# A change to a kernel

A Trainium2 kernel in raw Bass. Each change is traced through the code before it is run; then its result is given, and at the end why.

## The inputs

From the reference program:

~~~python
kernel_name = 'mk_decoder_preln_d2_seqx_r8_9e7971'
~~~

The reference program's inputs, by name, type and shape:

~~~text
x: float32 [4, 512, 128]
ctx_1024: float32 [4, 77, 128]
L0_attn_qkv_w: float32 [128, 384]
L0_attn_qkv_b: float32 [384]
L0_attn_qn_scale: float32 [8]
L0_attn_qn_bias: float32 [8]
L0_attn_kn_scale: float32 [8]
L0_attn_kn_bias: float32 [8]
L0_attn_ttt_gate: float32 [128, 512]
L0_attn_ttt_val: float32 [128, 512]
L0_attn_ttt_proj: float32 [512, 128]
L0_attn_proj_w: float32 [128, 128]
L0_attn_proj_b: float32 [128]
L0_xattn_Wq: float32 [128, 128]
L0_xattn_bq: float32 [128]
L0_xattn_Wk: float32 [128, 128]
L0_xattn_bk: float32 [128]
L0_xattn_Wv: float32 [128, 128]
L0_xattn_bv: float32 [128]
L0_xattn_Wo: float32 [128, 128]
L0_xattn_bo: float32 [128]
L0_ffn_w_up: float32 [512, 128]
L0_ffn_w_down: float32 [128, 512]
L1_attn_Wc: float32 [1280, 128]
L1_attn_bc: float32 [1280]
L1_attn_Wo: float32 [128, 1024]
L1_attn_bo: float32 [128]
L1_xattn_Wq: float32 [128, 512]
L1_xattn_Wkv: float32 [128, 1024]
L1_xattn_Wout: float32 [512, 128]
L1_xattn_gm: float32 [128]
L1_xattn_bm: float32 [128]
L1_xattn_gl: float32 [128]
L1_xattn_bl: float32 [128]
L1_ffn_Wq: float32 [16, 128, 8]
L1_ffn_Wk: float32 [16, 128, 8]
L1_ffn_Wv: float32 [16, 128, 8]
L1_ffn_gate_W: float32 [128, 8]
L1_ffn_W1: float32 [8, 128, 512]
L1_ffn_b1: float32 [8, 512]
L1_ffn_W2: float32 [8, 512, 128]
L1_ffn_b2: float32 [8, 128]
L1_ffn_ln1_g: float32 [128]
L1_ffn_ln1_b: float32 [128]
L1_ffn_ln2_g: float32 [128]
L1_ffn_ln2_b: float32 [128]
~~~

## The kernel

This version passes the check below. Parts that the changes do not touch are left out, as marked.

~~~python
import numpy as np
import concourse.bass as bass
from concourse import mybir
from contextlib import ExitStack
F32 = mybir.dt.float32
BF16 = mybir.dt.bfloat16
F32R = mybir.dt.float32r
U32 = mybir.dt.uint32
ALU = mybir.AluOpType
ACT = mybir.ActivationFunctionType
AX = mybir.AxisListType
BATCH, SEQ, D = 4, 512, 128
P = 128
QT = SEQ // P
TILES = BATCH * QT
CTX = 77
HEADS, HD = 16, 8
PAIRS = 8
GROUPS, LANE = 4, 32
# ... lines 20 to 23 left out
VD = 64
XH, XD = 8, 64
XK = SEQ + CTX
# ... lines 27 to 30 left out
def decoder_kernel(nc, x, ctx_1024, qkv_w, qkv_b, qn_scale, qn_bias, kn_scale, kn_bias, ttt_gate, ttt_val,
# ... lines 32 to 35 left out
    with stack:
# ... lines 37 to 41 left out
        ident = sb("ident", [P, P])
# ... lines 43 to 83 left out
        OTA = sb("OTA", [P, 4096])
        with nc.sbuf_tensor("QSTACK", [P, PAIRS, SEQ], F32R) as QSTACK:
            pass
        KMA = sb("KMA", [P, 8 * XK])
# ... lines 88 to 90 left out
        PB = sb("PB", [P, 2, XK])
        YN = sb("YN", [P, QT, D])
        Y2 = sb("Y2", [P, QT, D])
        YT = sb("YT", [P, SEQ])
# ... lines 95 to 128 left out
        biasraw = PB[:, :, :].rearrange("p r n -> p (r n)")[:, 0:1024]
# ... lines 130 to 173 left out
        PSUM = stack.enter_context(nc.psum_tensor("PSUM", [P, 8, 512], F32))
        def bank(i, n=512):
            return PSUM[:, i, 0:n]
# ... lines 177 to 209 left out
            prep.append((srcs, dst, rows, after))
        group([vrow[:, :]], V[:, :], NVEC, None)
        group([w0raw[:, i, :] for i in range(4)], W0T[:, :, :])
        group([ttt_tile for ttt_tile in (proj[:, m, :] for m in range(M))], projT)
        group([wcraw[:, i * P:(i + 1) * P] for i in range(0, 4)], WcT[:, 0:512])
        group([wcraw[:, i * P:(i + 1) * P] for i in range(4, 8)], WcT[:, 512:1024])
        group([wcraw[:, i * P:(i + 1) * P] for i in range(8, 10)], WcT[:, 1024:1280])
        group([wo1raw[:, i * P:(i + 1) * P] for i in range(0, 4)], Wo1T[:, 0:4, :])
        group([wo1raw[:, i * P:(i + 1) * P] for i in range(4, 8)], Wo1T[:, 4:8, :])
        group([ctxraw[0:CTX, b, :] for b in range(BATCH)], CT_all[:, :, :], CTX)
        group([ctxn[0:CTX, b, :] for b in range(BATCH)], CN_all[:, :, :], CTX, "ctx")
        group([ternq[:, 0, i * P:(i + 1) * P] for i in range(4)], upT[:, :], P, "tern")
        group([ternq[:, 1, i * P:(i + 1) * P] for i in range(4)], downT[:, :, :], P, "tern")
        NPREP = len(prep)
        NLN = 7
        NTR = 6
        s_zero, s_brow = sem("value_pads_zero"), sem("value_bias_ready")
        s_ctx = sem("context_row_ready")
        s_bT, s_bTs = sem("rows_transposed"), sem("rows_T_ready")
        s_pow, s_powd = sem("square_sums_ready"), sem("roots_ready")
        s_rowdone = sem("row_done")
        (s_scores, s_max, s_exp, s_cmoved, s_turned, s_moved, s_values, s_outs) = (
            sem(w) for w in ("scores_ready", "maxima_ready", "exp_ready", "context_probs_T_ready", "probs_turned",
# ... lines 233 to 242 stand in the diff
                self.row, self.causal, self.opening = row, causal, opening.split()
                self.query_tiles = ((3,), (2, 0), (1,)) if causal else tuple((t,) for t in range(QT))
                self.key_chunks = ((0,), (1,), (2, 3)) if causal else tuple((c,) for c in range(QT))
                self.units = len(self.key_chunks)
            def tiles(self, b, k):
                return b * (4 + 3) * PAIRS + self.row * 4 * PAIRS + k
            def stacks(self, b, s):
                return (2 * b + self.row) * PAIRS + s
            def groups(self, b, v):
                return b * 12 + (8 if self.causal else 0) + v
            def width(self, t):
                return (t + 1) * P if self.causal else SEQ
            def first(self, c):
                return c * P if self.causal else 0
            def probsT(self, s, c):
                if self.causal:
                    col = self.key_column(c)
                    return self.unit_probsT(s, min(c, 2))[:, :, col:col + SEQ - c * P]
                at = (4 * s + c) % 7 * 1024
                return PTA[:, at:at + 1024].rearrange("p (e q) -> p e q", e=2)
            def unit_probsT(self, s, i):
                if not self.causal:
                    return self.probsT(s, i)
                at, w = (s % 3) * 2560 + (0, 1024, 1792)[i], (512, 384, 384)[i]
                return PTA[:, at:at + 2 * w].rearrange("p (e q) -> p e q", e=2)
# ... lines 268 to 279 left out
        def paired_tensor(pe, b, a, value, finish, project_values=None):
            T = nc.tensor
            def pick(i):
                keys, s0 = i % 2 == 0, 2 * (i // 2)
                pe.wait_ge(m_parts, 4 * (2 * b + a.row) + (2 if keys else 4))
                if i >= 2:
                    pe.wait_ge(m_stacked, a.stacks(b, i - 1))
                weights, parts = (PICKK, 2) if keys else (PICKQ, 0)
                shift = 2 if keys else 1
                for j in range(2):
                    at = P * (s0 + j)
                    T.matmul(bank(2 + 2 * (i % 2) + j), weights[:, at + shift:at + shift + P], PARTS[:, parts, :],
                             start=True, stop=False)
                    last = T.matmul(bank(2 + 2 * (i % 2) + j), weights[:, at:at + P], PARTS[:, parts + 1, :],
                                    start=False, stop=True)
                last.then_inc(m_picked, 1)
            def scores(n):
                s, i = n // a.units, n % a.units
                k = a.score_bank(n)
                if a.causal:
                    if i == 0 or n == 5:
                        pe.wait_ge(m_stacked, a.stacks(b, PAIRS if n == 5 else 2 * (s // 2) + 2))
                    if n >= 6:
                        pe.wait_ge(m_exp, a.tiles(b, n - 5))
                    elif n:
                        pe.wait_ge(m_max, a.tiles(b, min(n, 4)))
                else:
                    if i == 0 or n == 6:
                        pe.wait_ge(m_stacked, a.stacks(b, PAIRS if n == 6 else 2 * (s // 2) + 2))
                    if n:
                        pe.wait_ge(m_max, a.tiles(b, n if n < 6 else n - 1))
                for t in a.query_tiles[i]:
                    at, w = a.query_column(t), a.width(t)
                    for e in range(2):
                        rows = slice(64 * e, 64 * e + 64)
                        last = T.matmul(PSUM[:, k + e, at:at + w], QSTACK[rows, s, t * P:(t + 1) * P], KSTACK[rows, s, 0:w],
                                        start=True, stop=not a.causal)
                    if a.causal:
                        for keep, mask in ((ident_bf, causal_bf), (ident_sw, causal_sw)):
                            for e in range(2):
                                rows = slice(64 * e, 64 * e + 64)
                                last = T.matmul(PSUM[:, k + e, at + t * P:at + (t + 1) * P], keep[rows, :], mask[rows, :],
                                                start=False, stop=mask is causal_sw)
                last.then_inc(m_scores, 1)
            def turn_maxima(s):
                if s == 0 and not a.causal:
                    pe.wait_ge(s_d_vs, b * 8 + 8)
                pe.wait_ge(m_split, a.stacks(b, s + 1))
                if s >= 3 and not a.causal:
                    pe.wait_ge(m_inv, b * PAIRS + s - 2)
                elif s >= 1:
                    pe.wait_ge(m_rows, a.stacks(b, s))
# ... lines 332 to 336 left out
                last.then_inc(m_turned, 1)
            def scores_T(s, i):
                k = a.units * s + i
                if i == 0:
                    pe.wait_ge(m_rows, a.stacks(b, s + 1))
                if a.causal:
                    if k == 0:
                        pe.wait_ge(m_stacked, a.stacks(b, PAIRS))
                    elif k + 3 < a.units * PAIRS:
                        pe.wait_ge(m_max, a.tiles(b, k + 4))
                    else:
                        pe.wait_ge(m_exp, a.tiles(b, k - 2))
                elif k >= 1:
                    pe.wait_ge(m_exp, a.tiles(b, k))
                for c in a.key_chunks[i]:
                    at, w = a.key_column(c), SEQ - a.first(c)
                    for e in range(2):
                        rows = slice(64 * e, 64 * e + 64)
                        last = T.matmul(PSUM[:, a.scoresT_bank(k) + e, at:at + w], KSTACK[rows, s, c * P:(c + 1) * P],
                                        QSTACK[rows, s, a.first(c):SEQ], start=True, stop=True)
                last.then_inc(m_scoresT, 1)
            def sum_rows(k, src, start, stop):
                for e in range(2):
                    for t in range(QT):
                        last = T.matmul(PSUM[t * LANE:(t + 1) * LANE, k, 0:P], half_ones[:, 16 - 16 * e:48 - 16 * e],
                                        src(e)[:, t * P:(t + 1) * P], start=start and e == 0, stop=stop and e == 1)
                return last
            def sums(s):
                if s == PAIRS - 1:
                    for c in range(QT):
                        last = sum_rows(0, lambda e: a.probsT(s, c)[:, e, :], c == 0, c == QT - 1)
                else:
# ... lines 369 to 385 stand in the diff
                    scores(n)
            n = {"v": iter(range(8)), "p": iter(range(PAIRS)), "t": iter(range(7)), "x": iter(range(1))}
            for step in a.opening:
                {"v": project_values, "p": pick, "t": tile, "x": turn_maxima}[step](next(n[step]))
            if a.causal:
                for s in range(PAIRS):
                    ahead = 3 * s + 5
                    odd = s % 2 == 1
                    scores_T(s, 0)
                    tile(ahead)
                    if s and not odd:
                        value(s - 1, 1)
                    scores_T(s, 1)
                    tile(ahead + 1)
                    if s and not odd:
                        value(s - 1, 2)
                    if s + 1 < PAIRS:
                        turn_maxima(s + 1)
                    scores_T(s, 2)
                    tile(ahead + 2)
                    if odd:
                        value(s, 0)
                    elif s:
                        value(s - 1, 3)
                for c in range(1, QT):
                    value(PAIRS - 1, c)
                finish(0, 3)
                finish(3, 1)
                return
            for s in range(PAIRS):
                ahead = 4 * s + 7
                scores_T(s, 0)
                tile(ahead)
                if s:
                    value(s - 1, 3)
                scores_T(s, 1)
                tile(ahead + 1)
                value(s, 0)
                if s + 1 < PAIRS:
                    turn_maxima(s + 1)
# ... lines 426 to 433 stand in the diff
                if s:
                    sums(s - 1)
# ... lines 436 to 442 stand in the diff
        def paired_scalar(act, b, a, values=None):
            A = nc.scalar
            def stack_rows(i):
                keys, s0 = i % 2 == 0, 2 * (i // 2)
                act.wait_ge(m_picked, a.stacks(b, i + 1))
                k = 2 + 2 * (i % 2)
                if keys:
                    last = A.activation(KSTACK[:, s0:s0 + 2, :], PSUM[:, k:k + 2, :], ACT.Identity, bias=max_row[:, 0:1])
                else:
                    last = A.activation(QSTACK[:, s0:s0 + 2, :], PSUM[:, k:k + 2, :], ACT.Copy)
                last.then_inc(m_stacked, 1)
            def max_rows(s):
                act.wait_ge(m_turned, a.stacks(b, s + 1))
                for rows in (slice(0, P),) if a.causal else (slice(32, 64), slice(64, 96)):
                    last = A.activation(QSTACK[rows, s, :], PSUM[rows, 7, :], ACT.Copy)
                last.then_inc(m_rows, 1)
            def copy_out(v):
                act.wait_ge(m_values, a.groups(b, v + 1))
                A.activation(OT[:, v, :], bank(6), ACT.Copy).then_inc(m_outs, 1)
            n = {"v": iter(range(8)), "p": iter(range(PAIRS)), "x": iter(range(1))}
            for step in a.opening:
                if step in n:
                    {"v": values, "p": stack_rows, "x": max_rows}[step](next(n[step]))
            for s in range(PAIRS):
                for i in range(a.units):
                    k = a.units * s + i
                    act.wait_ge(m_scoresT, a.tiles(b, k + 1))
# ... lines 470 to 472 left out
                    elif k >= 7:
# ... lines 474 to 476 left out
                        else:
                            act.wait_ge(m_acc01, b * (PAIRS - 1) + s)
                    probs, at = a.unit_probsT(s, i), a.scoresT_bank(k)
                    A.activation(probs, PSUM[:, at:at + 2, 0:probs.shape[2]], ACT.Exp).then_inc(m_exp, 1)
                    if i == 0 and s and not a.causal:
                        copy_out(s - 1)
                    if i == 0 and s >= 3 and s % 2 and a.causal:
                        copy_out((s - 3) // 2)
                    if i == 1 and s + 1 < PAIRS:
                        max_rows(s + 1)
            copy_out(3 if a.causal else PAIRS - 1)
        def paired_vector(dve, b, a, values=None):
            Vv = nc.vector
            def maxima(n):
                s, i = n // a.units, n % a.units
                k = a.score_bank(n)
                dve.wait_ge(m_scores, a.tiles(b, n + 1))
                for t in a.query_tiles[i]:
                    at = a.query_column(t)
                    last = Vv.tensor_reduce(negmax[:, s % 2, t, :], PSUM[:, k:k + 2, at:at + a.width(t)], AX.X, ALU.max,
                                            negate=True)
                last.then_inc(m_max, 1)
            def split_maxima(s):
                parts = maxparts[:, s % 2, :, 32:96].rearrange("p t (e c) -> p t e c", e=2)
                dve.drain()
                Vv.tensor_copy(parts[:, :, :, 0], negmax[:, s % 2, :, :])
                dve.drain()
                Vv.tensor_tensor(parts[:, :, :, 1], negmax[:, s % 2, :, :], parts[:, :, :, 0].bitcast(F32), ALU.subtract)\
                    .then_inc(m_split, 1)
# ... lines 506 to 516 stand in the diff
                    if n % a.units == a.units - 1:
                        split_maxima(n // a.units)
            n = {"v": iter(range(8)), "t": iter(range(7))}
            for step in a.opening:
                if step in n:
                    {"v": values, "t": tile}[step](next(n[step]))
            if a.causal:
                for n in range(5, a.units * PAIRS):
                    tile(n)
# ... lines 526 to 541 stand in the diff
            for s in range(PAIRS - 1):
                pool.wait_ge(m_exp, a.tiles(b, 4 * s + 2))
                if s >= 2:
                    pool.wait_ge(m_sums, b * PAIRS + s - 1)
                total = acc[s % 2].rearrange("p (e q) -> p e q", e=2)
                g.tensor_tensor(total, a.probsT(s, 0), a.probsT(s, 1), ALU.add).then_inc(m_acc01, 1)
                for c in (2, 3):
                    pool.wait_ge(m_exp, a.tiles(b, 4 * s + c + 1))
                    pool.drain()
                    last = g.tensor_tensor(total, total, a.probsT(s, c), ALU.add)
                last.then_inc(m_acc, 1)
            pool.drain()
        def triangles(pool, b, a):
            for s in range(PAIRS):
                for c in range(4):
                    pool.wait_ge(m_exp, a.tiles(b, 3 * s + min(c, 2) + 1))
                    nc.gpsimd.tensor_tensor(tri_turn[:, 4 * s + c:4 * s + c + 1], ones_col[:, :], ones_col[:, :], ALU.mult)
                    block = a.probsT(s, c)[:, :, 0:P]
                    nc.gpsimd.affine_select(out=block, in_=block, compare_op=ALU.is_ge, fill=0.0, base=0,
                                            pattern=[[0, 2], [1, P]], channel_multiplier=-1).then_inc(m_tri, 1)
            pool.drain()
        s_b_k, s_b_v, s_b_q, s_b_ks, s_b_vs, s_b_qs, s_b_km, s_b_o = (sem("x0_" + n) for n in (
            "k", "v", "q", "k_biased", "v_biased", "q_scaled", "k_masked", "out"))
        s_c_u, s_c_g, s_c_r1, s_c_T, s_c_Ts, s_c_o = (sem("ffn_" + n) for n in (
            "up", "gelu", "rms", "turned", "moved", "down"))
        s_d_q, s_d_qb, s_d_v, s_d_vx, s_d_vs, s_d_o = (sem("a1_" + n) for n in (
            "qk", "qk_biased", "v", "v_sloped", "v_ready", "out"))
        s_e_q, s_e_qs, s_e_k, s_e_ks, s_e_v, s_e_vs, s_e_o = (sem("x1_" + n) for n in (
            "q", "q_ready", "k", "k_masked", "v", "v_ready", "out"))
        s_f_q, s_f_qs, s_f_v, s_f_vs, s_f_o, s_f_g, s_f_d, s_f_e, s_f_c, s_f_cT, s_f_cTs, s_f_b2 = (
            sem("f1_" + n) for n in ("qk", "qk_ready", "v", "v_ready", "attn", "gate",
                                     "top_gap", "top_exp", "combine", "combine_turned", "combine_T", "b2"))
        s_f_h, s_f_hs, s_f_dn, s_f_acc = (sem("moe_" + n) for n in ("hidden", "relu", "down", "added"))
        PSF = PSUM[:, :, :].rearrange("p b n -> p (b n)")
        VP = VPA[:, :].rearrange("p (t h c) -> p t h c", t=QT, h=HEADS)
        QS = QXA[:, 0:512]
        Qraw = QXA[:, 512:1024]
        Kraw = QXA[:, 1024:1536]
        KT0 = QXA[:, 1536:2048]
        FT = Kraw
# ... lines 582 to 588 stand in the diff
        lanes = lambda ap: ap.rearrange("p (j g c) -> p j g c", j=4, g=4)
        xsums = rsums[:, :, :].rearrange("p t h -> p (t h)")[:, 0:UNITS]
        PTe = PTA[:, :].rearrange("p (r k q) -> p r k q", r=3, k=5)
        OT = OTA[:, :].rearrange("p (g q) -> p g q", q=SEQ)
        V1 = VA[:, :].rearrange("p (k n) -> p k n", k=QT)
        VX = VA[:, 0:2560].rearrange("p (k n) -> p k n", k=5)
        HC = VA[:, 0:2048].rearrange("p (t n) -> p t n", t=QT)
        HTC = PTA[:, 0:2048].rearrange("p (t n) -> p t n", t=QT)
        HE = PTA[:, 0:4096].rearrange("p (r m n) -> p r m n", r=2, m=M)
        QX = QXA[:, :].rearrange("p (g q) -> p g q", q=SEQ)
        ssq = sb("ssq", [P, 2, QT])
        root = sb("root", [P, 2, QT])
        logit = sb("logit", [P, QT, E])
        top = sb("top", [P, QT, E])
        topi = sb("topi", [P, QT, E], U32)
        topf = logit[:, :, :]
        comb = sb("comb", [P, QT, E])
        comb2 = rsums[:, :, 0:E]
        tw = rsums[:, :, E:E + 4]
        combT = QXA[0:E, 512:1024]
        GM, BM, GL, BL, BQ0, BK0, BCQ, BCK = range(8)
        B1C = 8
        QSC, QBI, KSC, KBI = range(40, 44)
        block = stack.enter_context(nc.Block())
# ... lines 613 to 639 left out
        def _(sp):
            def load(dst, src, s):
                sp.dma_start(dst, src).then_inc(s, 16)
            for i, w in enumerate((x0_Wq, x0_Wk, x0_Wv, x0_Wo)):
                load(w0raw[:, i, :], w, s_w0)
            load(proj, ttt_proj.rearrange("(m p) d -> p m d", p=P), s_w0)
            load(wcraw.rearrange("p (t d) -> p t d", d=D), a1_Wc.rearrange("(t p) d -> p t d", p=P), s_w0)
            load(wo1raw, a1_Wo, s_w0)
            load(ctxraw[0:CTX, :, :], ctx_1024.rearrange("b s d -> s b d"), s_w0)
            load(upraw.rearrange("p (t d) -> p t d", d=D), w_up.rearrange("(t p) d -> p t d", p=P), s_w0)
            load(downraw, w_down, s_w0)
            load(X[:, :, :], x.rearrange("b (t p) d -> p (b t) d", p=P), s_x)
            load(wqkv, qkv_w, s_wt)
            load(gate, ttt_gate, s_wt)
            load(val, ttt_val, s_wt)
            load(pw, proj_w, s_wt)
            load(bqkv, qkv_b.partition_broadcast(P), s_wt)
            load(bproj, proj_b.partition_broadcast(P), s_wt)
            load(kscale8, kn_scale.partition_broadcast(P), s_wt)
            load(kbias8, kn_bias.partition_broadcast(P), s_wt)
            for i, w in enumerate((x0_bv, x0_bo, a1_bo, f1_g1, f1_c1, f1_g2, f1_c2)):
                load(bc[:, i, :], w.partition_broadcast(P), s_wr)
            load(biasraw[96:128, :], a1_bc[256:1280].partition_broadcast(32), s_wr)
            load(Wq1[:, :], x1_Wq, s_wr)
            load(Wkv1[:, :], x1_Wkv, s_wr)
            load(Wout1[:, :, :], x1_Wout.rearrange("(m p) d -> p m d", p=P), s_wr)
            for i, w in enumerate((f1_Wq, f1_Wk, f1_Wv)):
                load(WF[:, i, :, :], w.rearrange("h d f -> d h f"), s_wr)
            load(gateW[:, :], f1_gate, s_wr)
            load(b2r[:, :], f1_b2, s_wr)
            load(W1[:, :, :], f1_W1.rearrange("e d f -> d e f"), s_wr)
            load(W2[:, :, :, :].rearrange("p e m d -> p (e m) d"), f1_W2.rearrange("e (m p) d -> p (e m) d", p=P), s_wr)
            sp.wait_ge(s_const, 1)
            for dst, src in ((ident_sw, ident_bf), (causal_sw, causal_bf)):
# ... lines 674 to 679 stand in the diff
            sp.wait_ge(s_out, 16 * BATCH)
        N_W0, N_WT, N_WR = 16 * 22, 16 * 8, 16 * 18
        @block.gpsimd
        def _(pool):
            g = nc.gpsimd
            g.memset(ident[:, :], 0.0)
            g.memset(ones[:, :], 1.0)
            g.memset(head_mask[:, :], 1.0)
            g.memset(half_mask[:, :], 0.0)
            g.memset(causal_bf[:, :], 0.0)
            g.memset(neg_half[:, :], -0.5)
            g.memset(pos_half[:, :], 0.5)
            g.memset(KM0[:, :, :], 0.0)
            g.memset(lane_max[:, :, :].bitcast(F32), 0.0)
            g.memset(ones_col[:, :], 1.0)
            g.memset(half_ones[:, :], 0.0)
            g.memset(maxparts[:, :, :, :].bitcast(F32), 0.0)
            g.iota(iota_i[:, :], pattern=[[1, E]], base=0, channel_multiplier=0)
            pool.drain()
            g.tensor_copy(iota8[:, :], iota_i[:, :])
            g.memset(half_mask[0:64, 0:1], 1.0)
            g.memset(half_ones[:, 16:32], 1.0)
            pool.drain()
            g.memset(half_mask[64:128, 1:2], 1.0)
            pool.drain()
            g.affine_select(out=ident[:, :], in_=ident[:, :], compare_op=ALU.not_equal, fill=1.0, base=0,
# ... lines 706 to 711 left out
            g.tensor_copy(ident_r[:, :], ident[:, :])
            g.tensor_tensor(max_row[:, 0:1], ident[:, 32:33], ident[:, 33:34], ALU.add)
            g.tensor_tensor(max_row[:, 1:2], ident[:, 64:65], ident[:, 65:66], ALU.add)
# ... lines 715 to 717 left out
            g.tensor_tensor(max_row[:, 1:2], ident[:, 96:97], ident[:, 97:98], ALU.add)
            pool.drain()
            g.tensor_copy(bias_rows[:, :], max_row[:, 1:2].to_broadcast([P, P]))
# ... lines 721 to 723 left out
            g.tensor_copy(ident_bf[:, :], ident[:, :]).then_inc(s_const, 1)
# ... lines 725 to 727 left out
            def chunk(c, more):
# ... lines 729 to 731 left out
                g.tensor_tensor(kraw, qkvs[:, :, 1, :], kscale.unsqueeze(1).to_broadcast([P, QT, D]), ALU.mult)
                pool.drain()
                g.tensor_tensor(Kn[:, bass.ds(c * QT, QT), :], kraw, kbias.unsqueeze(1).to_broadcast([P, QT, D]), ALU.add)\
# ... lines 735 to 762 left out
            for i in range(2):
                for e in range(2):
                    rows = slice(96 * e, 96 * e + LANE)
                    g.affine_select(out=pq[:, :, rows], in_=pq[:, :, rows], compare_op=ALU.not_equal, fill=1.0,
                                    base=1 + 2 * i - LANE * e, pattern=[[-64, PAIRS], [-1, LANE]], channel_multiplier=4)
                    g.affine_select(out=pk[:, :, rows], in_=pk[:, :, rows], compare_op=ALU.not_equal, fill=1.0,
                                    base=2 + i - LANE * e, pattern=[[-64, PAIRS], [-1, LANE]], channel_multiplier=4)
# ... lines 770 to 781 left out
            g.tensor_tensor(biasraw[tail, :], biasraw[tail, :], ident[tail, 97:98].to_broadcast([32, 1024]), ALU.mult)
            g.tensor_tensor(BROW[tail, :], BROW[tail, :].bitcast(F32), ident[tail, 96:97].to_broadcast([32, 1024]), ALU.mult)
# ... lines 784 to 808 left out
        def _(pe):
# ... lines 810 to 814 left out
            for i, (srcs, dst, rows, after) in enumerate(prep):
# ... lines 816 to 821 left out
                for j, s in enumerate(srcs):
                    last = T.transpose(PSUM[:, i % 7, j * rows:(j + 1) * rows], s, ident[0:rows, 0:rows])
# ... lines 824 to 826 left out
            def turn_inputs(c):
                for j in range(QT):
                    pe.wait_ge(n_in.done, c * QT + (j + 1))
                    last = T.transpose(PSUM[:, 0, j * P:(j + 1) * P], YN[:, j, :], ident[:, :])
                last.then_inc(s_yT, 1)
            def chunk(c, more, first=False):
                pe.wait_ge(s_yTs, c + 1)
                for j in range(QT):
                    T.matmul(PSUM[:, 1 + j, 0:384], YT[:, j * P:(j + 1) * P], wqkv, start=True, stop=True)\
# ... lines 836 to 840 left out
                for w in range(2):
                    pe.wait_ge(s_qk, c + 1)
                    for j in range(QT):
                        last = T.transpose(PSUM[:, 5 + w, j * P:(j + 1) * P], qkvs[:, j, w, :], ident[:, :])
# ... lines 845 to 852 left out
            with pe.Fori(0, STEPS) as step:
# ... lines 854 to 861 left out
                for t in range(TILES):
                    n, par = step * TILES + t, t % 2
                    pe.wait_ge(s_h, n + 1)
                    for m in range(M):
                        last = T.transpose(PSUM[:, 2, m * P:(m + 1) * P], hh[par][:, m * P:(m + 1) * P], ident[:, :])
# ... lines 867 to 877 left out
                    T.transpose(PSUM[:, 3, 128:256], dp, ident[:, :]).then_inc(s_dpT, 1)
# ... lines 879 to 884 left out
                for i in range(3):
                    pe.wait_ge(s_x0, step * 3 + i + 1)
                    for m in range(M):
                        last = T.transpose(PSUM[:, 1 + i, m * P:(m + 1) * P], nx[i][:, m * P:(m + 1) * P], ident[:, :])
# ... lines 889 to 968 left out
            def turn_tiles(src, norm=None):
                for j in range(QT):
                    if norm is not None:
                        pe.wait_ge(n_b.done, QT * (norm - 1) + (j + 1))
                    last = T.transpose(PSUM[:, 7, j * P:(j + 1) * P], src[:, j, :], ident[:, :])
# ... lines 974 to 984 left out
            quads = [slice(LANE * g, LANE * (g + 1)) for g in range(GROUPS)]
# ... lines 986 to 1005 left out
            for b in range(BATCH):
# ... lines 1007 to 1011 left out
                def project(dst, n, weights, s):
                    for j in range(QT):
                        for k in range(n):
                            last = T.matmul(PSUM[:, dst, j * P:(j + 1) * P], OT[:, k, j * P:(j + 1) * P], weights[:, k, :],
# ... lines 1016 to 1020 left out
                def lane_maxima(j):
                    for g, rows in enumerate(quads):
                        last = T.matmul(bank(4 - 4 * (j % 2) + g), lane_rows[rows, j:j + 1].to_broadcast([LANE, P]),
# ... lines 1024 to 1038 left out
                for j in range(4):
                    pe.wait_ge(s_x_exp, X0 + b * 4 + max(j + 1, 3))
                    for g in range(GROUPS):
                        last = T.matmul(PSUM[g * LANE:(g + 1) * LANE, 4 + j, :], VP[0:CTX, 0, 4 * g + j, :], PT0[j][:, g, :],
                                        start=True, stop=True)
                    last.then_inc(s_x_v, 1)
                for t in range(QT):
                    for j in range(4):
                        if t == 0:
                            pe.wait_ge(s_x_vs, X0 + b * 4 + j + 1)
                        last = T.transpose(PSUM[:, t, j * P:(j + 1) * P], OT[:, j, t * P:(t + 1) * P], ident[:, :])
                    last.then_inc(s_x_T, 1)
                for t in range(QT):
                    pe.wait_ge(s_x_n, X0 + b * QT + t + 1)
                    last = T.transpose(PSUM[:, 4, t * P:(t + 1) * P], Y2[:, t, :], ident[:, :])
# ... lines 1054 to 1060 left out
                for t in range(QT):
                    T.matmul(bank(t), YT[:, t * P:(t + 1) * P], upT[:, :], start=True, stop=True).then_inc(s_c_u, 1)
                for t in range(QT):
# ... lines 1064 to 1066 left out
                    for m in range(M):
                        last = T.transpose(PSUM[:, 4 + t % 2, m * P:(m + 1) * P], HC[:, t, m * P:(m + 1) * P], ident[:, :])
# ... lines 1069 to 1076 left out
                T.matmul(bank(1), WcT[:, P:2 * P], YT[:, :], start=True, stop=True).then_inc(s_d_q, 1)
                T.matmul(bank(0), WcT[:, 0:P], YT[:, :], start=True, stop=True).then_inc(s_d_q, 1)
                def project_values(n):
                    if n >= 2:
                        pe.wait_ge(s_d_vs, b * 8 + n - 1)
                    T.matmul(bank(6 + n % 2), YT[:, (n // 2) * P:(n // 2 + 1) * P],
# ... lines 1083 to 1085 left out
                def value(s, c):
                    if s == 0 and c == 0:
                        pe.wait_ge(s_d_vs, b * 8 + 8)
                    pe.wait_ge(m_exp, full.tiles(b, 4 * s + c + 1))
                    if c == 0 and s:
                        pe.wait_ge(m_outs, full.groups(b, s))
                    for e in range(2):
                        h = 2 * s + e
                        last = T.matmul(PSUM[e * VD:(e + 1) * VD, 6, :], V1[:, c, h * VD:(h + 1) * VD],
# ... lines 1095 to 1097 left out
                def finish(first, n):
                    if first == 0:
                        pe.wait_ge(m_max, full.tiles(b, 4 * PAIRS))
                    for s in range(first, first + n):
                        pe.wait_ge(m_norm, b * PAIRS + s + 1)
                        for j in range(QT):
                            last = T.matmul(bank(2 + j, D), OT[:, s, j * P:(j + 1) * P], Wo1T[:, s, :],
# ... lines 1105 to 1109 left out
                for p in range(4):
                    T.matmul(bank(p), Wq1[:, p * P:(p + 1) * P], YT[:, :], start=True, stop=True).then_inc(s_e_q, 1)
                for p in range(4):
# ... lines 1113 to 1115 left out
                    T.matmul(bank(kb), Wkv1[:, p * P:(p + 1) * P], YT[:, :], start=True, stop=True)
                    T.matmul(bank(kb + 1, CTX), Wkv1[:, p * P:(p + 1) * P], CN[:, :], start=True, stop=True)\
                        .then_inc(s_e_k, 1)
                for c in range(5):
                    if c < 4:
                        pe.wait_ge(s_e_qs, b * 4 + c + 1)
                        T.matmul(bank(c), YT[:, c * P:(c + 1) * P], Wkv1[:, 512:1024], start=True, stop=True)\
# ... lines 1123 to 1129 left out
                def score(i):
                    h, t, sb_ = i // 4, i % 4, 2 * (i % 2)
                    T.matmul(bank(sb_), QX[:, h // 2, t * P:(t + 1) * P], KM8[:, h, 0:SEQ], start=True, stop=True)
                    return T.matmul(bank(sb_ + 1, CTX), QX[:, h // 2, t * P:(t + 1) * P], KM8[:, h, SEQ:XK],
                                    start=True, stop=True)
                def turn(k):
# ... lines 1136 to 1139 left out
                    for c in range(4):
                        T.transpose(PSUM[:, 4 + k % 2, c * P:(c + 1) * P], PBX[k % 3][:, c * P:(c + 1) * P], ident[:, :])
                    if h and t == 0:
                        pe.wait_ge(s_cmoved, b * 8 + h)
                    T.transpose(PSUM[0:CTX, 7, t * P:(t + 1) * P], PBX[k % 3][:, SEQ:XK], ident[:, :]).then_inc(s_turned, 1)
# ... lines 1145 to 1157 left out
                def spread_inverse(v):
                    pe.wait_ge(s_xi, b * 4 + v + 1)
                    pe.wait_ge(s_outs, b * 4 + v + 1)
                    for t in range(QT):
                        for e in range(2):
                            last = T.matmul(PSUM[e * XD:(e + 1) * XD, 6, t * P:(t + 1) * P],
                                            inv[:, 4 * e + t:4 * e + t + 1].to_broadcast([P, XD]), ident[:, :], start=True, stop=True)
                    last.then_inc(s_xsp, 1)
                def project_pairs(first, n):
                    for v in range(first, first + n):
                        for j in range(QT):
                            last = T.matmul(bank(j, D), OT[:, v, j * P:(j + 1) * P], Wout1[:, v, :], start=(v == 0), stop=(v == 3))
                    if first + n == 4:
                        last.then_inc(s_e_o, 1)
                for i in range(UNITS + 2):
# ... lines 1173 to 1179 left out
                    v, at = divmod(k - XG, XG)
                    if v >= 0:
                        for c in {1: (0, 1), 2: (2, 3), 3: (4,)}.get(at, ()):
                            value(v, c)
                        if at == 5:
# ... lines 1185 to 1194 left out
                for i in (1, 0):
                    T.matmul(bank(i), WF[:, i, :, :].rearrange("p h d -> p (h d)"), YT[:, :], start=True, stop=True)\
                        .then_inc(s_f_q, 1)
                for c in range(QT):
                    last = T.matmul(PSUM[:, 6, c * P:(c + 1) * P], YT[:, c * P:(c + 1) * P],
                                    WF[:, 2, :, :].rearrange("p h d -> p (h d)"), start=True, stop=True)
                last.then_inc(s_f_v, 1)
                def value(s, c):
# ... lines 1203 to 1207 left out
                    for lane in range(4):
                        st_, h = s - 1 + lane // 2, 2 * (s - 1) + lane
                        last = T.matmul(PSUM[lane * LANE:(lane + 1) * LANE, 6, c * P:SEQ], VP[:, c, h, :],
# ... lines 1211 to 1213 left out
                def finish(first, n):
                    if first == 0:
                        pe.wait_ge(m_exp, causal.tiles(b, 3 * PAIRS))
                    for g in range(first, first + n):
                        pe.wait_ge(m_outs, causal.groups(b, g + 1))
                        for j in range(QT):
                            last = T.transpose(PSUM[:, 2 + j, g * P:(g + 1) * P], OT[:, g, j * P:(j + 1) * P], ident[:, :])
# ... lines 1221 to 1224 left out
                for t in range(QT):
                    last = T.matmul(PSUM[:, 6, t * E:(t + 1) * E], YT[:, t * P:(t + 1) * P], gateW[:, :],
                                    start=True, stop=True)
                last.then_inc(s_f_g, 1)
                def up(e):
                    for m in range(M):
                        if e >= 1:
                            pe.wait_ge(s_f_hs, (b * E + e - 1) * M + m + 1)
                        T.matmul(bank(m), W1[:, e, m * P:(m + 1) * P], YT[:, :], start=True, stop=True).then_inc(s_f_h, 1)
# ... lines 1234 to 1245 left out
                for t in range(QT):
                    last = T.transpose(PSUM[0:E, 7, t * P:(t + 1) * P], comb[:, t, :], ident[:, :])
# ... lines 1248 to 1272 left out
        def _(act):
            A = nc.scalar
            def load(dst, src, s):
                act.dma_start(dst, src).then_inc(s, 16)
            for i, w in enumerate((x1_gm, x1_bm, x1_gl, x1_bl, x0_bq, x0_bk)):
                load(vrow[i:i + 1, :], w.rearrange("(o d) -> o d", o=1), s_w0)
            load(vrow[6:8, :], a1_bc[0:256].rearrange("(o d) -> o d", o=2), s_w0)
            load(vrow[8:40, :], f1_b1.rearrange("e (m d) -> (e m) d", d=D), s_w0)
            for i, w in enumerate((qn_scale, qn_bias, kn_scale, kn_bias)):
                load(vrow[40 + i:41 + i, :].rearrange("o (h d) -> o h d", d=HD),
                     w.rearrange("(o d) -> o d", o=1).unsqueeze(1).to_broadcast([1, HEADS, HD]), s_w0)
# ... lines 1284 to 1296 left out
            A.activation(aI, ident[:, :], ACT.Copy, scale=NS_A)
            def copy_inputs(c):
                act.wait_ge(s_yT, c + 1)
                A.activation(YT[:, :], bank(0), ACT.Copy).then_inc(s_yTs, 1)
            def chunk(c, more):
# ... lines 1302 to 1306 left out
                A.activation(QTall[:, bass.ds(c * SEQ, SEQ)], bank(5), ACT.Identity, scale=V[:, QSC:QSC + 1],
                             bias=V[:, QBI:QBI + 1]).then_inc(s_qkTs, 1)
                act.wait_ge(s_qkT, 2 * c + 2)
                A.activation(KTall[:, bass.ds(c * SEQ, SEQ)], bank(6), ACT.Identity, scale=V[:, KSC:KSC + 1],
# ... lines 1311 to 1377 left out
            for b in range(BATCH):
                trs = iter(range(2, NTR + 2))
                def rows_T(scale=None, bias=None):
                    act.wait_ge(s_bT, b * NTR + next(trs))
                    if scale is None:
                        A.activation(YT[:, :], bank(7), ACT.Copy).then_inc(s_bTs, 1)
                    else:
                        A.activation(YT[:, :], bank(7), ACT.Identity, scale=scale, bias=bias).then_inc(s_bTs, 1)
# ... lines 1386 to 1405 left out
                def values(n):
# ... lines 1407 to 1409 left out
                paired_scalar(act, b, full, values)
# ... lines 1411 to 1418 left out
                def exp(i):
# ... lines 1420 to 1422 left out
                    at = 1024 * (i % 2)
                    A.activation(PBX[i % 3][:, 0:XK], PSF[:, at:at + XK], ACT.Exp, bias=nmax[:, 0, i % 3:i % 3 + 1],
# ... lines 1425 to 1434 left out
                for i in range(UNITS + 2):
                    if i < UNITS:
                        exp(i)
# ... lines 1438 to 1470 left out
        def _(dve):
# ... lines 1472 to 1496 left out
            for dst, src in ((kscale, kscale8), (kbias, kbias8)):
                Vv.tensor_copy(dst.rearrange("p (h d) -> p h d", d=HD), src.unsqueeze(1).to_broadcast([P, HEADS, HD]))
            def norm_inputs(c):
                ln_vector(dve, n_in, c + 1, [X[:, bass.ds(c * QT + j, 1), :].rearrange("p o d -> p (o d)") for j in range(QT)],
                          [YN[:, j, :] for j in range(QT)])
            def chunk(c, more, first=False):
# ... lines 1503 to 1508 left out
                for j in range(QT):
                    dve.wait_ge(s_qkv, c * QT + (j + 1))
                    Vv.tensor_tensor(qkvs[:, j, :, :].rearrange("p w d -> p (w d)"), PSUM[:, 1 + j, 0:256], bqkv[:, 0:256], ALU.add)
                    Vv.tensor_tensor(Vn[:, bass.ds(c * QT + j, 1), :].rearrange("p o d -> p (o d)"), PSUM[:, 1 + j, 256:384],
# ... lines 1513 to 1521 left out
                Vv.reciprocal(normw[:, 0:128], normw[:, 128:256])
                dve.drain()
                Vv.tensor_tensor(g3, g3, normw[:, 0:128].unsqueeze(2).to_broadcast([P, P, HD]), ALU.mult).then_inc(s_qk, 1)
# ... lines 1525 to 1530 left out
            with dve.Fori(0, STEPS) as step:
# ... lines 1532 to 1567 left out
                Vv.reciprocal(sm[:, 12:15], sm[:, 8:11])
# ... lines 1569 to 1599 left out
            def add_out(c):
                dve.wait_ge(s_fy, c + 1)
                xs = X[:, c * QT:(c + 1) * QT, :]
                Vv.tensor_tensor(Y2[:, :, :], PSUM[:, 5, :].rearrange("p (t d) -> p t d", d=D),
                                 bproj.unsqueeze(1).to_broadcast([P, QT, D]), ALU.add)
# ... lines 1605 to 1623 left out
            def context_masked(n):
                dve.wait_ge(s_b_ks, n + 1)
                Vv.tensor_tensor(KM0[:, :, 0:CTX], KT0[:, 0:CTX].unsqueeze(1).to_broadcast([P, GROUPS, CTX]),
                                 lane_mask[:, :].unsqueeze(2).to_broadcast([P, GROUPS, CTX]), ALU.mult).then_inc(s_b_km, 1)
# ... lines 1628 to 1645 left out
            Vv.tensor_reduce(rsums[:, 0, 0:4], ident[:, :].rearrange("p (g j c) -> p j g c", g=4, c=2)[:, 0:4, :, :],
# ... lines 1647 to 1656 left out
            for b in range(BATCH):
# ... lines 1658 to 1666 left out
                def rows(i):
                    return bc[:, i, :].unsqueeze(1).to_broadcast([P, QT, D])
                def tok(n):
                    return bank(n).rearrange("p (t d) -> p t d", d=D)
                def split(i, raw):
                    Vv.tensor_copy(PARTS[:, 2 * i, :], raw).then_inc(m_parts, 1)
                    dve.drain()
                    Vv.tensor_tensor(PARTS[:, 2 * i + 1, :], raw, PARTS[:, 2 * i, :].bitcast(F32), ALU.subtract)\
                        .then_inc(m_parts, 1)
                Vv.tensor_tensor(xs, xs, rows(BO0), ALU.add)
                for j in range(4):
                    dve.wait_ge(s_x_v, X0 + b * 4 + j + 1)
                    Vv.tensor_copy(OT[:, j, :], bank(4 + j)).then_inc(s_x_vs, 1)
                for t in range(QT):
                    dve.wait_ge(s_x_T, X0 + b * QT + t + 1)
                    inverse = rsums[:, t, :].rearrange("p (g j) -> p j g", g=4)
                    Vv.reciprocal(inverse, lanes(PSUM[:, t, :])[:, :, :, HD])
                    dve.drain()
                    Vv.tensor_tensor(Y2[:, t, :].rearrange("p (g j d) -> p j g d", g=4, j=4), lanes(PSUM[:, t, :])[:, :, :, 0:HD],
                                     inverse.unsqueeze(3).to_broadcast([P, 4, GROUPS, HD]), ALU.mult).then_inc(s_x_n, 1)
# ... lines 1687 to 1697 left out
                Vv.reciprocal(root[:, 0, :], root[:, 0, :]).then_inc(s_c_r1, 1)
# ... lines 1699 to 1706 left out
                Vv.reciprocal(root[:, 1, :], root[:, 1, :])
# ... lines 1708 to 1717 left out
                def values(n):
# ... lines 1719 to 1721 left out
                paired_vector(dve, b, full, values)
# ... lines 1723 to 1730 left out
                for p in range(4):
                    dve.wait_ge(s_e_k, b * 4 + p + 1)
                    kb = 512 * (4 + 2 * (p % 2))
                    for e in range(2):
                        last = Vv.tensor_scalar(KM8[:, 2 * p + e, 0:XK], PSF[:, kb:kb + XK], half_mask[:, e:e + 1], None, ALU.mult)
                    last.then_inc(s_e_ks, 1)
                def invert_sums(v):
# ... lines 1738 to 1740 left out
                    Vv.reciprocal(inv, xsums[:, XG * v:XG * (v + 1)]).then_inc(s_xi, 1)
                def copy_values(v):
                    dve.wait_ge(s_values, b * 4 + v + 1)
                    Vv.tensor_copy(OT[:, v, :], bank(6)).then_inc(s_outs, 1)
                def normalise(v):
                    dve.wait_ge(s_xsp, b * 4 + v + 1)
                    Vv.tensor_tensor(OT[:, v, :], OT[:, v, :], bank(6), ALU.mult).then_inc(s_xn, 1)
                for i in range(UNITS):
                    dve.wait_ge(s_scores, b * UNITS + i + 1)
                    at = 1024 * (i % 2)
                    Vv.tensor_reduce(nmax[:, 0, i % 3:i % 3 + 1], PSF[:, at:at + XK], AX.X, ALU.max, negate=True).then_inc(s_max, 1)
                    v, at = divmod(i - XG, XG)
                    if v >= 0:
                        if at == 3:
                            invert_sums(v)
                        if at == 5:
                            copy_values(v)
                        if at == 7:
                            normalise(v)
                invert_sums(3)
                copy_values(3)
                normalise(3)
# ... lines 1763 to 1774 left out
                Vv.reciprocal(rsums[:, :, :], PSUM[:, 2:6, :].rearrange("p t (h c) -> p t h c", c=LANE)[:, :, :, HD])
                dve.drain()
                for j in range(QT):
                    Vv.tensor_tensor(Y2[:, j, :].rearrange("p (h d) -> p h d", d=HD), bank(2 + j).rearrange("p (h c) -> p h c", c=LANE)[:, :, 0:HD],
                                     rsums[:, j, :].unsqueeze(2).to_broadcast([P, HEADS, HD]), ALU.mult)
# ... lines 1780 to 1803 left out
                Vv.reciprocal(tw[:, 2, :], tw[:, 2, :])
# ... lines 1805 to 1865 left out
~~~

## The check

Each version is built for the chip and then run in the instruction-level simulator with its race detector on. The run must end, and the outputs must be finite and agree with the reference within bounds. A version can fail by a data race, a semaphore race, a deadlock, NaN or inf, wrong values, a read of memory that it has not written, or a refusal by the build. The simulator fills memory that was never written with NaN and refuses most reads of bytes that still belong to an earlier tile.

## Change 1, to the kernel above

~~~diff
--- before.py
+++ after.py
@@ -233,10 +233,10 @@
                              "probs_T_ready", "values_ready", "values_copied"))
         UNITS, XG = 4 * 8, 8
         s_xi, s_xsp, s_xn = (sem("x1_" + n) for n in ("sums_inverted", "spread", "values_normalised"))
-        (m_parts, m_picked, m_stacked, m_scores, m_max, m_split, m_turned, m_rows, m_scoresT, m_exp, m_acc01,
+        (m_parts, m_picked, m_stacked, m_scores, m_max, m_split, m_turned, m_rows, m_scoresT, m_exp, m_acc01, m_replica,
          m_acc, m_sums, m_inv, m_spread, m_norm, m_values, m_outs) = (sem("m_" + w) for w in (
             "parts", "picked", "stacked", "scores", "max", "max_split", "max_turned", "max_rows", "scores_T",
-            "exp", "sum01", "sum0123", "sums", "inverted", "spread", "normalised", "values", "values_copied"))
+            "exp", "sum01", "replicated", "sum0123", "sums", "inverted", "spread", "normalised", "values", "values_copied"))
         m_tri = sem("m_triangle_cleared")
         class Paired:
             def __init__(self, row, causal, opening):
@@ -369,17 +369,16 @@
                     pe.wait_ge(m_acc, b * (PAIRS - 1) + s + 1)
                     pe.wait_ge(m_rows, a.stacks(b, min(s + 3, PAIRS)))
                     if s:
-                        pe.wait_ge(m_norm, b * PAIRS + s)
+                        pe.wait_ge(m_inv, b * PAIRS + s)
                     last = sum_rows(7, lambda e: acc[s % 2][:, e * SEQ:(e + 1) * SEQ], True, True)
                 last.then_inc(m_sums, 1)
             def spread(s):
                 pe.wait_ge(m_inv, b * PAIRS + s + 1)
-                pe.wait_ge(m_rows, a.stacks(b, min(s + 4, PAIRS)))
                 for t in range(QT):
                     for e in range(2):
                         at = t * LANE + 16 * e
-                        last = T.matmul(PSUM[e * VD:(e + 1) * VD, 1 if s == PAIRS - 1 else 7, t * P:(t + 1) * P],
-                                        ident[:, at:at + 1].to_broadcast([P, VD]), inv_pair[s % 2], start=True, stop=True)
+                        last = T.matmul(PSUM[e * VD:(e + 1) * VD, 7, t * P:(t + 1) * P],
+                                        ident[:, at:at + 1].to_broadcast([P, VD]), inverses, start=True, stop=True)
                 last.then_inc(m_spread, 1)
             def tile(n):
                 if n < a.units * PAIRS:
@@ -426,8 +425,6 @@
                 scores_T(s, 2)
                 tile(ahead + 2)
                 value(s, 1)
-                if s >= 2:
-                    spread(s - 2)
                 scores_T(s, 3)
                 tile(ahead + 3)
                 value(s, 2)
@@ -436,7 +433,6 @@
             value(PAIRS - 1, 3)
             pe.wait_ge(m_max, a.tiles(b, a.units * PAIRS))
             sums(PAIRS - 1)
-            spread(PAIRS - 2)
             finish(0, 6)
             spread(PAIRS - 1)
             finish(6, 2)
@@ -506,11 +502,16 @@
             def invert(s):
                 dve.wait_ge(m_sums, b * PAIRS + s + 1)
                 k = 0 if s == PAIRS - 1 else 7
-                Vv.reciprocal(inv_pair[s % 2], PSUM[:, k, 0:P]).then_inc(m_inv, 1)
+                Vv.reciprocal(inverses, PSUM[:, k, 0:P]).then_inc(m_inv, 1)
             def normalise(s):
                 dve.wait_ge(m_outs, a.groups(b, s + 1))
-                dve.wait_ge(m_spread, b * PAIRS + s + 1)
-                Vv.tensor_tensor(OT[:, s, :], OT[:, s, :], bank(1 if s == PAIRS - 1 else 7), ALU.mult).then_inc(m_norm, 1)
+                if s == PAIRS - 1:
+                    dve.wait_ge(m_spread, b + 1)
+                    factors = bank(7)
+                else:
+                    dve.wait_ge(m_replica, 8 * 16 * (b * (PAIRS - 1) + s + 1))
+                    factors = inv_rows
+                Vv.tensor_tensor(OT[:, s, :], OT[:, s, :], factors, ALU.mult).then_inc(m_norm, 1)
             def tile(n):
                 if n < a.units * PAIRS:
                     maxima(n)
@@ -526,16 +527,14 @@
                 return
             for s in range(PAIRS):
                 ahead = 4 * s + 7
-                tile(ahead)
-                tile(ahead + 1)
-                tile(ahead + 2)
+                for i in range(a.units):
+                    tile(ahead + i)
                 if s >= 2:
                     normalise(s - 2)
-                tile(ahead + 3)
                 if s:
                     invert(s - 1)
+            normalise(PAIRS - 2)
             invert(PAIRS - 1)
-            normalise(PAIRS - 2)
             normalise(PAIRS - 1)
         def paired_pool(pool, b, a):
             g = nc.gpsimd
@@ -582,7 +581,8 @@
         acc = [QXA[:, 0:1024], QXA[:, 1024:2048]]
         PBX = [PB[:, 0, :], PB[:, 1, :], VA[:, 2560:2560 + XK]]
         inv = rinv[:, :, :].rearrange("p a b -> p (a b)")
-        inv_pair = [PB[:, i, 0:P] for i in range(2)]
+        inverses = PB[:, 0, 0:P]
+        inv_rows = YT[:, :]
         KM8 = KMA[:, :].rearrange("p (h k) -> p h k", h=8)
         PT0 = [PTA[0:CTX, 2048 * j:2048 * (j + 1)].rearrange("p (g q) -> p g q", g=4) for j in range(3)]
         PT0.append(VA[0:CTX, 0:2048].rearrange("p (g q) -> p g q", g=4))
@@ -674,6 +674,16 @@
                 for first in (0, 64):
                     load(dst[first:first + 64, :], src[64 - first:128 - first, :], s_swap)
             for b in range(BATCH):
+                for s in range(PAIRS - 1):
+                    sp.wait_ge(m_inv, b * PAIRS + s + 1)
+                    if s:
+                        sp.wait_ge(m_norm, b * PAIRS + s)
+                    for e in range(2):
+                        for t in range(QT):
+                            at = t * LANE + 16 * e
+                            row = inverses[at:at + 1, :]
+                            load(inv_rows[e * VD:(e + 1) * VD, t * P:(t + 1) * P],
+                                 bass.AP(row.tensor, row.offset, [[2 * XK, 1], [0, VD], [1, P]]), m_replica)
                 sp.wait_ge(s_rowdone, b + 1)
                 sp.dma_start(out[bass.ds(b, 1), :, :].rearrange("o (t p) d -> p (o t) d", p=P),
                              X[:, bass.ds(b * QT, QT), :]).then_inc(s_out, 16)
~~~

### Trace

1. The diff, in order.
 - The semaphore list gains `m_replica`, in the matching position with the name "replicated".
 - `sums(s)`: the bank 7 guard changes from `m_norm` to `m_inv`.
 - `spread`: its `m_rows` wait is gone; it always writes bank 7 and reads `inverses`.
 - The PE loop loses `spread(s - 2)`, and the tail loses `spread(PAIRS - 2)`.
 - `invert` writes `inverses`. `normalise` waits `m_replica` and reads `inv_rows` for pairs 0 to 6; it waits `m_spread` at b+1 and reads bank 7 for pair 7.
 - DVE order: four tiles, `normalise(s-2)`, `invert(s-1)`; tail `normalise(6)`, `invert(7)`, `normalise(7)`.
 - Aliases: `inverses = PB[:, 0, 0:P]`, `inv_rows = YT[:, :]`.
 - SP: per batch, 7 pairs of 8 DMAs from `inverses` into YT.

2. Semaphore names. The left tuple reads m_exp, m_acc01, m_replica, m_acc, and the strings read exp, sum01, replicated, sum0123. Eighteen became nineteen on both sides, in matching order.

3. Bank 7 in `sums`. In PE iteration s the order is `turn_maxima(s+1)`, then `sums(s-1)`. With s=3, `sums(2)` writes bank 7. Earlier users are the turned rows of pair 4, read by ACT, and `sums(1)`, read by DVE in `invert(1)`. `sums(2)` waits `m_rows` at `min(2+3, 8)` = 5 pairs, so `max_rows(4)` is done, and `m_inv` at b*8+2, so `invert(1)` is done. With pairs 0 to 6 no longer spread there, no `normalise` read of those pairs remains in that bank. The new wait covers the real reader.

4. Does `turn_maxima` lose protection when the spreads go? `turn_maxima(4)` runs in iteration 3, before `sums(2)`. It waits `m_inv` at b*8+2, which covers `sums(1)`; the read of the turned rows of pair 3 was covered when `sums(1)` waited for `m_rows` at 4. For `turn_maxima(3)`, `sums(0)` had waited `m_rows` at 3 and `m_inv` at b*8+1 is awaited. Last trip: `turn_maxima(7)` waits `m_inv` at 5, and the last `sums` was pair 4. Both removed waits of the spread are matched by these.

5. Final spread. `sums(7)` writes bank 0. `spread(7)` waits `m_inv` at b*8+8, which comes after `invert(6)`, the last bank 7 reader, and after `invert(7)` wrote `inverses`. Its removed `m_rows` wait at 8 is already met by `sums(6)`, with min(9,8) = 8. `m_spread` now rises once per batch, and DVE waits b+1. The next printed bank 7 writer, `turn_tiles` with a norm, follows DVE's norm and therefore `normalise(7)`.

6. Single `inverses` buffer: can `invert(s)` overwrite rows the DMAs still read? In DVE iteration s=2 the order is `normalise(0)`, then `invert(1)`. `normalise(0)` waits `8 * 16 * (b*7 + 1)`: 128 at b=0. Eight DMAs at 16 each make exactly 128 only when all have landed, and pair 1's DMAs need `m_inv` at 2, so none can fill the count. At the tail, `normalise(6)` waits 896 and precedes `invert(7)`. For b=1, pair 0 the value is 1024, again the full total. The Trainium skill's DMA page warns of in-flight DMAs sharing a semaphore; the wait on the whole outstanding total avoids that case.

7. YT as a destination. Pair s>0 issues only after `m_norm` at b*8+s, so `normalise(s-1)` has read YT. For pair 0, YT's readers are the Q, K and V projections on PE. These precede `sums(0)` on PE; `m_sums`, then `invert(0)`, then `m_inv` lead to SP. The TensorE page of the Trainium skill states that matmuls complete in program order, so that chain orders the reads. ACT's next `rows_T` write follows the output projection and norm, which follow `m_norm`. Lines that might alias YT elsewhere are left out.

8. Are the copied values right? The old matmul selected row at = 32t+16e into partitions 64e to 64e+63, columns 128t onwards. The DMA takes `inverses[at:at+1, :]` to the same rectangle. Pair t=3, e=1 reads row 112 and fills [64:128, 384:512]. The eight rectangles cover all of [128, 512].

9. Is the DMA legal? PB is `[P, 2, XK]`, so one partition is 2*589 = 1178 elements, which matches `2 * XK`. The source stays in one partition: dim 0 has count 1, then a zero step of 64, then 128 contiguous elements. A source may repeat. The destination steps partitions only in dim 0. The source has shape [1, 64, 128] against [64, 128]; element counts agree at 8192, while the Trainium skill does not say whether the builder demands equal ranks. That remains a doubt. For dtype, PB and YT both come from the default `sb`, as does `ident`, which is memset without the `.bitcast(F32)` that the F32R tensors need; no cast appears, so SP is allowed.

10. Deadlock trial. PE iteration s=2: `turn_maxima(3)` needs `invert(0)`, which DVE reaches after tile 14; PE issued tile 14 in iteration 1. `sums(1)` needs the same `m_inv` at 1. DVE iteration 2 takes tiles 15 to 18, which PE issues in iteration 2, then `normalise(0)`, needing `m_outs` at 1 (`copy_out(0)` on ACT during pair 1) and SP's pair 0 DMAs, needing only `m_inv` at 1. At the tail PE issues `sums(7)` before `finish(0, 6)`. DVE has done `normalise(5)` in iteration 7, then `invert(6)`, `normalise(6)` (SP needs `m_inv` 7 and `m_norm` 6), then `invert(7)`, after which PE can spread. No cycle forms.

11. SP's other duties. All weight loads and the swap loads are issued before the batch loop. SP waits `s_rowdone` after pair 6; that does not feed anything earlier in the same batch. By b=1, `m_norm` stands at 8, and pair 0 waits `m_inv` at 9. The highest `m_replica` value is 3584.

12. DVE order. Moving tile(ahead+3) before `normalise` affects n = 4s+10, whose remainder mod 4 is 2, so `split_maxima` stays with tile(ahead). `normalise` reads `OT`, written by ACT and guarded by `m_outs`, and no DVE result without a drain is newly consumed.

13. Weighing: the riskiest new access is the DMA read of the single `inverses` buffer with the replica in YT; `normalise`'s full-count `m_replica` wait before each `invert` closes the read side, and SP's `m_norm` wait closes YT. An open doubt is builder acceptance of the rank-3 source. The forecast is that the version passes.

Verdict before the run: it passes the check (chance of passing: 77 in 100).

### Result

The version passed the check. It also gave the right result on a Trainium2 chip.

## Why change 1 passed

A near version failed with a data race:

~~~text
PsumBankConflict: PSUM bank conflict (core 0): PE WRITE(PSUM) and the earlier DVE READ(PSUM) both use PSUM bank 7, partitions 0-31, and nothing orders them: the earlier instruction is DVE instruction #636 and engine PE is only synchronized with DVE instructions through #634.
Prior Instruction I-14261 : DVE Reciprocal wait:S[m_sums]>=6 out=[dt.float32@PB_set:[[1178, 128], [1, 128]]] in=[dt.float32@PSUM_set+3584:[[4096, 128], [1, 128]]]  update:S[m_inverted]++1
[cut]
~~~

From that version to this one:

~~~diff
--- before.py
+++ after.py
@@ -369,4 +369,6 @@
                     pe.wait_ge(m_acc, b * (PAIRS - 1) + s + 1)
                     pe.wait_ge(m_rows, a.stacks(b, min(s + 3, PAIRS)))
+                    if s:
+                        pe.wait_ge(m_inv, b * PAIRS + s)
                     last = sum_rows(7, lambda e: acc[s % 2][:, e * SEQ:(e + 1) * SEQ], True, True)
                 last.then_inc(m_sums, 1)
~~~

The weakest place is bank 7 in `sums(6)`. `turn_maxima(s+1)` runs earlier in the same PE iteration than `sums(s-1)` and, for pairs from 3 up, waits `m_inv` at `b * PAIRS + s - 2` of its own argument. That already covers the preceding `invert` for `sums(1)` to `sums(5)`. In iteration 7 there is no `turn_maxima(8)`; the last such wait asks for 5, so only `invert(4)` is known to be done. The added `pe.wait_ge(m_inv, b * PAIRS + s)` asks for 6 at b=0 and covers `invert(5)`.

The near version lacks exactly that wait. Its message names the DVE Reciprocal with `S[m_sums]>=6`, which is `invert(5)` of batch 0, reading bank 7, against a PE write. The message does not print the PE instruction; it is likely the first matmul of `sums(6)`. Before the change, `pe.wait_ge(m_norm, b * PAIRS + s)` gave the order, since `normalise(5)` follows `invert(5)` on DVE.

The rule, from the PSUM page and the message, is that two engines on one bank and quadrant must be ordered. On the DMA side, `normalise(s)` waits for all 128 new increments of `m_replica` before `invert(s+1)` rewrites `inverses`, and SP's `m_norm` wait protects YT for pairs 1 to 6; for pair 0 the chain through `m_sums` and `m_inv` does.

The trace in hindsight. The forecast was right. Step 3 decided it: the `m_inv` wait covers the DVE reader of bank 7. It worked `sums(2)`, where `turn_maxima(4)` already asks for `m_inv` at 2, and did not single out `sums(6)`, the one trip where the new wait is indispensable. Step 4 reached the count 5 for `turn_maxima(7)`, which shows the gap.

Recounted: 128, 896, 1024 and 3584 for `m_replica`, 1178 for the PB row, and tiles 15 to 18 all hold. 

The result settles step 9's doubt: the builder accepts the [1, 64, 128] source. Step 7 left open possible YT aliases in left-out lines, and step 5's claim on `turn_tiles` partly rests on left-out norm code; the pass reports no conflict there.

To carry over. When a wait guarding a reused PSUM bank is replaced or removed, run the last trips by hand. A neighbouring call that supplies the order in the middle of the loop may be skipped at the end, as `turn_maxima` is before `sums(6)`.
